# Token-shift mix of the final batch rebuilt from pre-scaled previous rows, with the tail of the Scalar and Vector streams reordered around it

A Trainium2 kernel in raw Bass, reviewed for correctness before it was run.

## The reference

~~~python
import numpy as np
import jax
import jax.numpy as jnp
def _softmax(x, axis=-1):
    return jax.nn.softmax(x, axis=axis)
def _gelu(x):
    return jax.nn.gelu(x, approximate=True)
def _silu(x):
    return jax.nn.silu(x)
def _sigmoid(x):
    return jax.nn.sigmoid(x)
def _layernorm(x, axis=-1, eps=1e-05):
    m = jnp.mean(x, axis=axis, keepdims=True)
    v = jnp.var(x, axis=axis, keepdims=True)
    return (x - m) / jnp.sqrt(v + eps)
def _scatter_add(tgt, idx, src, axis=0):
    return tgt.at[idx].add(src)
def _segment_sum(src, seg, n):
    return jax.ops.segment_sum(src, seg, n)
kernel_name = 'mk_flamingo_gated_d1_seqx_r4_4faa87'
def setup_inputs(seed: int=0):
    np.random.seed(seed)
    _w = jnp.asarray
    def _rec_inputs():
        import jax
        import jax.numpy as jnp
        _rk = jax.random.key(seed)
        x = 7.22e-05 + 1 * jax.random.normal(jax.random.fold_in(_rk, 1), (8, 512, 256), jnp.float32)
        _lenS = 512 - jax.random.randint(jax.random.fold_in(_rk, 7), (8,), 0, max(1, 512 // 4) + 1, jnp.int32)
        _lenS2 = 512 - jax.random.randint(jax.random.fold_in(_rk, 8), (8,), 0, max(1, 512 // 4) + 1, jnp.int32)
        _ctx_1024P = jax.random.normal(jax.random.fold_in(_rk, 11), (8, 16, 256), jnp.float32)
        _ctx_1024c = jax.random.dirichlet(jax.random.fold_in(_rk, 511), 0.3 * jnp.ones((16,), jnp.float32), (8, 512))
        _ctx_1024t = jnp.einsum('bsk,bkd->bsd', _ctx_1024c, _ctx_1024P)
        _ctx_1024t = _ctx_1024t * jax.lax.rsqrt(jnp.mean(jnp.square(_ctx_1024t)) + 1e-12) * 0.953939
        ctx_1024 = 4.13588e-05 + 0.999923 * (_ctx_1024t + 0.3 * jax.random.normal(jax.random.fold_in(_rk, 611), (8, 512, 256), jnp.float32))
        _g = jax.random.normal(jax.random.fold_in(_rk, 9001), (2, 1), jnp.float32)
        _g = jnp.sign(_g) * jnp.maximum(jnp.abs(_g), 1.0) + (_g == 0) * 1.0
        g_xattn = _g[0]
        g_ffn = _g[1]
        return (x, ctx_1024, g_xattn, g_ffn)
    x, ctx_1024, g_xattn, g_ffn = _rec_inputs()
    def _L0_xattn_setup():
        import jax, jax.numpy as jnp
        import numpy as np
        B, T, D, H = (4, 512, 256, 1024)
        S = 64
        EPS = 1e-05
        def _layer_norm(x, gamma, beta):
            mu = jnp.mean(x, axis=-1, keepdims=True)
            var = jnp.mean(jnp.square(x - mu), axis=-1, keepdims=True)
            return (x - mu) * jax.lax.rsqrt(var + EPS) * gamma + beta
        def _aft_local(emb, wq, bq, wk, bk, wv, bv, wo, bo, pos_bias):
            q = emb @ wq + bq
            k = emb @ wk + bk
            v = emb @ wv + bv
            idx = jnp.arange(T)
            mask = (jnp.abs(idx[:, None] - idx[None, :]) < S).astype(pos_bias.dtype)
            w = pos_bias * mask
            max_k = jnp.max(k, axis=1, keepdims=True)
            max_w = jnp.max(w, axis=1, keepdims=True)
            ek = jnp.exp(k - max_k)
            ew = jnp.exp(w - max_w)
            num = jnp.einsum('tj,bjd->btd', ew, ek * v)
            den = jnp.einsum('tj,bjd->btd', ew, ek)
            y = jax.nn.sigmoid(q) * num / den
            return y @ wo + bo
        key = jax.random.key(seed)
        ks = jax.random.split(key, 16)
        sd = 0.02
        return {'x': jax.random.normal(ks[0], (B, T, D), jnp.float32), 'pos_encod': jax.random.normal(ks[1], (B, T, D), jnp.float32), 'wq': jax.random.normal(ks[2], (D, D), jnp.float32) * sd, 'bq': jnp.zeros((D,), jnp.float32), 'wk': jax.random.normal(ks[3], (D, D), jnp.float32) * sd, 'bk': jnp.zeros((D,), jnp.float32), 'wv': jax.random.normal(ks[4], (D, D), jnp.float32) * sd, 'bv': jnp.zeros((D,), jnp.float32), 'wo': jax.random.normal(ks[5], (D, D), jnp.float32) * sd, 'bo': jnp.zeros((D,), jnp.float32), 'pos_bias': jax.random.normal(ks[6], (T, T), jnp.float32) * sd, 'gamma': jnp.ones((D,), jnp.float32), 'beta': jnp.zeros((D,), jnp.float32), 'w1': jax.random.normal(ks[7], (D, H), jnp.float32) * sd, 'b1': jnp.zeros((H,), jnp.float32), 'w2': jax.random.normal(ks[8], (H, D), jnp.float32) * sd, 'b2': jnp.zeros((D,), jnp.float32)}
    _L0_xattn_all = _L0_xattn_setup()
    _L0_xattn_in = {k: v for k, v in _L0_xattn_all.items() if k in ('wq', 'bq', 'wk', 'bk', 'wv', 'bv', 'wo', 'bo', 'pos_bias', 'gamma', 'beta', 'w1', 'b1', 'w2', 'b2')}
    del _L0_xattn_all
    def _L0_ffn_setup():
        import jax, jax.numpy as jnp
        import numpy as np
        DIM = 256
        def _reference_tuple_inner(x, W_r, W_k, W_v, mu_r, mu_k):
            B, T, C = x.shape
            x_prev = jnp.concatenate([jnp.zeros((B, 1, C), x.dtype), x[:, :-1, :]], axis=1)
            xr = mu_r * x + (1.0 - mu_r) * x_prev
            xk = mu_k * x + (1.0 - mu_k) * x_prev
            r = jax.nn.sigmoid(jnp.einsum('btc,dc->btd', xr, W_r))
            k = jnp.einsum('btc,dc->btd', xk, W_k)
            k_act = jnp.square(jax.nn.relu(k))
            out = r * jnp.einsum('btc,dc->btd', k_act, W_v)
            new_state = x[:, -1, :]
            return (out, new_state)
        key = jax.random.key(seed)
        ks = jax.random.split(key, 6)
        B, T, C = (8, 512, DIM)
        x = jax.random.normal(ks[0], (B, T, C), dtype=jnp.float32)
        s = 1.0 / np.sqrt(C)
        W_r = jax.random.uniform(ks[1], (C, C), jnp.float32, -s, s)
        W_k = jax.random.uniform(ks[2], (C, C), jnp.float32, -s, s)
        W_v = jax.random.uniform(ks[3], (C, C), jnp.float32, -s, s)
        mu_r = jax.random.uniform(ks[4], (C,), jnp.float32)
        mu_k = jax.random.uniform(ks[5], (C,), jnp.float32)
        return {'x': x, 'W_r': W_r, 'W_k': W_k, 'W_v': W_v, 'mu_r': mu_r, 'mu_k': mu_k}
    _L0_ffn_all = _L0_ffn_setup()
    _L0_ffn_in = {k: v for k, v in _L0_ffn_all.items() if k in ('W_r', 'W_k', 'W_v', 'mu_r', 'mu_k')}
    del _L0_ffn_all
    return {'x': x, 'ctx_1024': ctx_1024, 'g_xattn': g_xattn, 'g_ffn': g_ffn, 'L0_xattn_wq': _L0_xattn_in['wq'], 'L0_xattn_bq': _L0_xattn_in['bq'], 'L0_xattn_wk': _L0_xattn_in['wk'], 'L0_xattn_bk': _L0_xattn_in['bk'], 'L0_xattn_wv': _L0_xattn_in['wv'], 'L0_xattn_bv': _L0_xattn_in['bv'], 'L0_xattn_wo': _L0_xattn_in['wo'], 'L0_xattn_bo': _L0_xattn_in['bo'], 'L0_xattn_pos_bias': _L0_xattn_in['pos_bias'], 'L0_xattn_gamma': _L0_xattn_in['gamma'], 'L0_xattn_beta': _L0_xattn_in['beta'], 'L0_xattn_w1': _L0_xattn_in['w1'], 'L0_xattn_b1': _L0_xattn_in['b1'], 'L0_xattn_w2': _L0_xattn_in['w2'], 'L0_xattn_b2': _L0_xattn_in['b2'], 'L0_ffn_W_r': _L0_ffn_in['W_r'], 'L0_ffn_W_k': _L0_ffn_in['W_k'], 'L0_ffn_W_v': _L0_ffn_in['W_v'], 'L0_ffn_mu_r': _L0_ffn_in['mu_r'], 'L0_ffn_mu_k': _L0_ffn_in['mu_k']}
def reference(x, ctx_1024, g_xattn, g_ffn, L0_xattn_wq, L0_xattn_bq, L0_xattn_wk, L0_xattn_bk, L0_xattn_wv, L0_xattn_bv, L0_xattn_wo, L0_xattn_bo, L0_xattn_pos_bias, L0_xattn_gamma, L0_xattn_beta, L0_xattn_w1, L0_xattn_b1, L0_xattn_w2, L0_xattn_b2, L0_ffn_W_r, L0_ffn_W_k, L0_ffn_W_v, L0_ffn_mu_r, L0_ffn_mu_k):
    import jax
    import jax.numpy as jnp
    def _L0_xattn_ref(x, pos_encod, wq, bq, wk, bk, wv, bv, wo, bo, pos_bias, gamma, beta, w1, b1, w2, b2):
        import jax, jax.numpy as jnp
        import numpy as np
        B, T, D, H = (4, 512, 256, 1024)
        S = 64
        EPS = 1e-05
        def _layer_norm(x, gamma, beta):
            mu = jnp.mean(x, axis=-1, keepdims=True)
            var = jnp.mean(jnp.square(x - mu), axis=-1, keepdims=True)
            return (x - mu) * jax.lax.rsqrt(var + EPS) * gamma + beta
        def _aft_local(emb, wq, bq, wk, bk, wv, bv, wo, bo, pos_bias):
            q = emb @ wq + bq
            k = emb @ wk + bk
            v = emb @ wv + bv
            idx = jnp.arange(T)
            mask = (jnp.abs(idx[:, None] - idx[None, :]) < S).astype(pos_bias.dtype)
            w = pos_bias * mask
            max_k = jnp.max(k, axis=1, keepdims=True)
            max_w = jnp.max(w, axis=1, keepdims=True)
            ek = jnp.exp(k - max_k)
            ew = jnp.exp(w - max_w)
            num = jnp.einsum('tj,bjd->btd', ew, ek * v)
            den = jnp.einsum('tj,bjd->btd', ew, ek)
            y = jax.nn.sigmoid(q) * num / den
            return y @ wo + bo
        emb = x + pos_encod
        attn = _aft_local(emb, wq, bq, wk, bk, wv, bv, wo, bo, pos_bias)
        a = _layer_norm(attn + emb, gamma, beta)
        ff = jax.nn.relu(a @ w1 + b1) @ w2 + b2
        return _layer_norm(ff + a, gamma, beta)
    def _L0_ffn_ref(x, W_r, W_k, W_v, mu_r, mu_k):
        import jax, jax.numpy as jnp
        import numpy as np
        DIM = 256
        def _reference_tuple_inner(x, W_r, W_k, W_v, mu_r, mu_k):
            B, T, C = x.shape
            x_prev = jnp.concatenate([jnp.zeros((B, 1, C), x.dtype), x[:, :-1, :]], axis=1)
            xr = mu_r * x + (1.0 - mu_r) * x_prev
            xk = mu_k * x + (1.0 - mu_k) * x_prev
            r = jax.nn.sigmoid(jnp.einsum('btc,dc->btd', xr, W_r))
            k = jnp.einsum('btc,dc->btd', xk, W_k)
            k_act = jnp.square(jax.nn.relu(k))
            out = r * jnp.einsum('btc,dc->btd', k_act, W_v)
            new_state = x[:, -1, :]
            return (out, new_state)
        return _reference_tuple_inner(x, W_r, W_k, W_v, mu_r, mu_k)[0]
    x = x + jnp.tanh(g_xattn[0]) * _L0_xattn_ref(_layernorm(x, axis=-1), ctx_1024, L0_xattn_wq, L0_xattn_bq, L0_xattn_wk, L0_xattn_bk, L0_xattn_wv, L0_xattn_bv, L0_xattn_wo, L0_xattn_bo, L0_xattn_pos_bias, L0_xattn_gamma, L0_xattn_beta, L0_xattn_w1, L0_xattn_b1, L0_xattn_w2, L0_xattn_b2)
    x = x + jnp.tanh(g_ffn[0]) * _L0_ffn_ref(_layernorm(x, axis=-1), L0_ffn_W_r, L0_ffn_W_k, L0_ffn_W_v, L0_ffn_mu_r, L0_ffn_mu_k)
    return x
_drawn_inputs = setup_inputs
def setup_inputs(seed=0):
    import zlib
    import numpy as np
    out = dict(_drawn_inputs(seed))
    spreads = {'L0_xattn_bq': (0.0, 0.8),
     'L0_xattn_bk': (0.0, 2.0),
     'L0_xattn_bv': (0.0, 0.8),
     'L0_xattn_bo': (0.0, 0.409),
     'L0_xattn_gamma': (1.0, 0.2),
     'L0_xattn_beta': (0.0, 0.1),
     'L0_xattn_b1': (0.0, 0.449),
     'L0_xattn_b2': (0.0, 0.1)}
    factors = {'L0_xattn_wq': 8.0,
     'L0_xattn_wk': 8.0,
     'L0_xattn_wv': 6.059,
     'L0_xattn_wo': 5.14,
     'L0_xattn_pos_bias': 34.888,
     'L0_ffn_W_r': 5.358,
     'L0_ffn_mu_r': 8.0}
    for name, (base, spread) in spreads.items():
        noise = np.random.default_rng([zlib.crc32(name.encode()), seed]).standard_normal(out[name].shape)
        drawn = base * np.exp(spread * noise) if base else spread * noise
        out[name] = jnp.asarray(drawn.astype(out[name].dtype))
    for name, factor in factors.items():
        out[name] = (out[name] * factor).astype(out[name].dtype)
    return out
~~~

## The kernel before

This version passed the check below.

Parts that the change does not touch are left out, as marked.

~~~python
from contextlib import ExitStack
import concourse.bass as bass
from concourse import mybir
F32 = mybir.dt.float32
F32R = mybir.dt.float32r
ALU = mybir.AluOpType
ACT = mybir.ActivationFunctionType
AX_X = mybir.AxisListType.X
P = 128
BATCH = 8
T = 512
D = 256
H = 1024
BAND = 64
EPS = 1e-5
TT = T // P
DC = D // P
HC = H // P
NQ = HC // 2
PAIR = 1024
HD = 6
WIN = 2 * P
FAR = 64 + TT
FIRST_DVE = 2
SQ = 32
NB = P // SQ
FIRST_EK = 2
FIRST_MID = 1
FIRST_EMB = 3
NU = 8
C_BQ, C_BK, C_GAMMA, C_BETA, C_MUR, C_MUK, C_B1 = range(0, 7 * DC, DC)
C_GX = C_B1 + HC
C_GF = C_GX + 1
NVEC = C_GF + 1
# ... lines 35 to 38 left out
def flamingo_gated_block(nc, A_x, A_ctx, A_vec, A_rows, A_far, A_pos, A_wk, A_wq, A_wv, A_wo,
                         A_w1, A_w2, A_fk, A_fr, A_fv, out):
    ctx = ExitStack()
    with ctx:
        def sb(name, cols, dt=F32):
            return ctx.enter_context(nc.sbuf_tensor(name, [P, cols], dt))[:, :]
        def sem(name):
            return ctx.enter_context(nc.semaphore(name))
# ... lines 47 to 101 left out
        UNIT_STAGE = [0, 1, 0, 1, 2, 3, 2, 3]
        KINDS = ("head", "mid", "ff", "fin")
        VE = {"head": 2, "mid": 2, "ff": 1, "fin": 2}
# ... lines 105 to 112 left out
        ps = ctx.enter_context(nc.psum_tensor("ps", [P, 4 * PAIR], F32))
# ... lines 114 to 158 left out
                                                           sem("ff_half_done"))
        x_beta_done, scaled_done, x1_done = sem("x_beta_done"), sem("scaled_done"), sem("x1_done")
        fin_turned, xn_t_done, delta_done = sem("fin_turned"), sem("xn_t_done"), sem("delta_done")
        xk_done, xr_done, mu_k_done, mu_r_done = sem("xk_done"), sem("xr_done"), sem("mu_k_done"), sem("mu_r_done")
        xk_hi_done, xk_lo_done, xr_hi_done, xr_lo_done = (sem("xk_hi_done"), sem("xk_lo_done"), sem("xr_hi_done"),
                                                              sem("xr_lo_done"))
        fk_done, fr_done, fv_done = sem("fk_done"), sem("fr_done"), sem("fv_done")
        relu_k_done, sq_done, sq_hi_done, sq_lo_done, tanh_r_done = (sem("relu_k_done"), sem("sq_done"), sem("sq_hi_done"),
                                                                   sem("sq_lo_done"), sem("tanh_r_done"))
        gated_done, out_done = sem("gated_done"), sem("out_done")
        ek_landed, sums_landed, mid_landed, emb_landed, fin_landed = (sem("ek_landed"), sem("sums_landed"), sem("mid_landed"),
                                                                      sem("emb_landed"), sem("fin_landed"))
        room_filled, key_room_filled = sem("room_filled"), sem("key_room_filled")
        log_done, guess_done, inverse_done = sem("log_done"), sem("guess_done"), sem("inverse_done")
        key_room, sum_room, mid_room, emb_room, fin_room = (
            nc.dram_tensor(f"{k}_room", [P * n], F32, kind="Internal").ap()
            for k, n in (("key", PAIR), ("sum", DC * SQ), ("mid", PAIR), ("emb", PAIR), ("fin", PAIR)))
        last_norm_dve, last_sq_lo = sem("last_norm_dve"), sem("last_sq_lo")
        def after(eng, s, count):
            if not isinstance(count, int) or count > 0:
                eng.wait_ge(s, count)
        def most(count, top):
            return min(count, top) if isinstance(count, int) else count
        def has(n):
            return not isinstance(n, int) or 0 <= n < BATCH
        def f32(ap):
            return ap.bitcast(F32)
        def tile(ap, a, n=D):
            return ap[:, a * n:(a + 1) * n]
        def low(eng, dst, src, hi, ready, count, done):
            eng.wait_ge(ready, count)
            eng.tensor_tensor(dst, src, f32(hi), ALU.subtract).then_inc(done, 1)
        def xk_low(eng, n):
            low(eng, xk_lo, xk, xk_hi, xk_hi_done, DC * (n + 1), xk_lo_done)
        def xr_split(n):
            return (ew_hi, ew_lo) if n >= BATCH - 3 else (ev_hi, ev_lo)
        def xr_low(eng, n):
# ... lines 196 to 204 left out
        fin_blocks, fin_square = xk, out_sb
        def by_squares(ap):
            return ap.rearrange("p (a x j) -> p x a j", a=NB, j=SQ)
        def by_columns(ap):
            return ap.rearrange("p (x a j) -> p x a j", a=NB, j=SQ)
        def keys_moved(n):
# ... lines 211 to 253 left out
        FIRST_LOG = 2
# ... lines 255 to 263 left out
            if is_last(n) and q >= 2:
                eng.wait_ge(*((v_done, BATCH) if q == 2 else (wo_done, BATCH)))
            else:
                after(eng, w2_done, NQ * n + q - 1)
        def relu_pair(n, q):
            if is_last(n):
                return (0, 2, 1, 0)[q]
            if n == 0:
                return (0, 2, 0, 1)[q]
            return (0, 2, 1, 0)[q] if n == BATCH - 2 else (0, 2, 0, 0)[q]
        def value_pair(n):
            return 1 if n <= BATCH - 3 else 0
        def half(ap, h):
            return ap[:, PAIR // 2 * h:PAIR // 2 * (h + 1)]
        def chunk(ap, h, c):
            return half(ap, h)[:, D * c:D * (c + 1)]
        def xn_half(h, shift):
            return xn_t.rearrange("p (c t) -> p c t", c=DC)[:, :, 2 * P * h + shift:2 * P * (h + 1) + shift]
        last_delta_t, last_xk_t, last_xr_t, last_y = hid[0], hid[1], gate_q, y
        def fin_tiles(n):
            return TT - 1 if n == BATCH - 2 else TT // 2
        def x1_of(n):
            return emb[BATCH % 2] if is_last(n) else x1
        def run_steps(eng, step):
            for n in range(1, BATCH):
                step(n, n % 2)
        def ew_window(j):
            return pair(3)[:, j * WIN:j * WIN + width(j)]
        def band(ap, j):
            return ap[:, j * WIN:j * WIN + width(j)]
        block = ctx.enter_context(nc.Block())
        def rows_of(a, n):
            return a.rearrange("b (a p) d -> p b a d", p=P)[:, bass.ds(n, 1)]
        W1_UNITS = (2, 3)
        SQUARES = {0: (A_wk, A_wq), 1: (A_wv, A_wo), 6: (A_fk, A_fr), 7: (A_fv,)}
        def load_unit(eng, u):
            dst = stage[UNIT_STAGE[u]]
# ... lines 301 to 313 left out
        def _(sp):
# ... lines 315 to 326 left out
            def store(n):
                sp.wait_ge(out_done, n + 1)
                sp.dma_start(rows_of(out, n), out_sb.rearrange("p (b a d) -> p b a d", b=1, a=TT)).then_inc(out_stored, 16)
            def to_room(room, blocks):
# ... lines 331 to 351 left out
            def spread_mid(n):
# ... lines 353 to 355 left out
                sp.wait_ge(room_filled, mid_stored(n))
                sp.wait_ge(hid_lo_done, 2 * NQ * n)
                from_room(mid_square, mid_room, mid_landed)
            def store_emb(n):
# ... lines 360 to 379 left out
            load_unit(sp, 0)
            sp.dma_start(vec, A_vec).then_inc(vec_landed, 16)
            load_x(1)
            load_ctx(1, 1)
# ... lines 384 to 429 left out
            for h in range(2):
                sp.wait_ge(out_done, BATCH + h)
                sp.dma_start(rows_of(out, BATCH - 1)[:, :, 2 * h:2 * h + 2],
                             half(last_y, h).rearrange("p (b a d) -> p b a d", b=1, a=2)).then_inc(out_stored, 16)
            sp.wait_ge(out_stored, 16 * (BATCH + 1))
        @block.gpsimd
        def _(pool):
            def stats(kind, n):
# ... lines 438 to 449 left out
                if kind != "ff":
                    pool.wait_ge(rs_done[kind], n + 1)
                    pool.tensor_tensor(nmr[kind], nm[kind], rs[kind], ALU.mult).then_inc(nmr_done[kind], 1)
            def with_row(dst, src, row, op, done):
                r = row.rearrange("p (o d) -> p o d", o=1).to_broadcast([P, TT, D])
                pool.tensor_tensor(dst.rearrange("p (a d) -> p a d", a=TT), src.rearrange("p (a d) -> p a d", a=TT), r, op
                                   ).then_inc(done, 1)
            def add_row(ap, row, done):
                with_row(ap, ap, row, ALU.add, done)
            def scale_a(n, p):
# ... lines 460 to 465 left out
            def unit_low(u):
                pool.wait_ge(w_hi_done, u + 1)
                pool.tensor_tensor(w_lo[u], stage[UNIT_STAGE[u]], f32(w_hi[u]), ALU.subtract).then_inc(w_lo_done[u], 1)
            def emb_plus_bo(n, p):
                pool.wait_ge(emb_turned, emb_turns(n))
# ... lines 471 to 528 left out
            def step(i, p):
# ... lines 530 to 537 left out
                    emb_square_low(pool, d)
                if has(d):
                    emb_plus_bo(d, 1 - p)
                pool.wait_ge(xr_done, DC * (a + 1))
                y_low(pool, i)
                xk_low(pool, a)
                xr_low(pool, a)
                if has(e):
                    stats("head", e)
                stats("mid", i)
                sq_low(pool, a)
                if has(e):
                    make_emb(pool, e, p)
                scale_a(i, p)
                x_plus_beta(b)
                if has(d):
                    ek_low(pool, d)
                if is_last(i):
                    finish_a(i, p)
                stats("ff", b)
                stats("fin", b)
            run_steps(pool, step)
            def last_stats(kind, h):
                mvs = mv[kind].rearrange("p (a s) -> p s a", s=2)
                cols = slice(2 * h, 2 * h + 2)
                pool.wait_ge(mv_done[kind], TT * (BATCH - 1) + 2 * h + 2)
                pool.wait_ge(rs_done[kind] if kind == "ff" else nmr_done[kind], BATCH - 1)
                pool.tensor_tensor(ve[kind][:, cols], mvs[:, 1][:, cols], eps_col[:, cols], ALU.add).then_inc(ve_done[kind], 1)
                if kind == "fin":
                    pool.tensor_tensor(nm[kind][:, cols], mvs[:, 0][:, cols], minus_one[:, cols], ALU.mult
                                       ).then_inc(ve_done[kind], 1)
                pool.wait_ge(ve_done[kind], VE[kind] * (BATCH - 1 + h + 1))
                pool.wait_ge(*((norm_done["fin"], TT * (BATCH - 1)) if kind == "fin" else (x1_done, TT * (BATCH - 1))))
                pool.tensor_tensor(rs[kind][:, cols], ve[kind][:, cols], minus_half[:, cols], ALU.pow
                                   ).then_inc(rs_done[kind], 1)
                if kind == "fin":
                    pool.wait_ge(rs_done[kind], BATCH + h)
# ... lines 575 to 586 left out
            pool.wait_ge(sq_hi_done, BATCH)
            pool.tensor_tensor(half(sq_lo, 0), half(last_xk_t, 0), f32(half(sq_hi, 0)), ALU.subtract).then_inc(sq_lo_done, 1)
        @block.vector
        def _(dve):
# ... lines 591 to 606 left out
            def emb_low(n):
                dve.wait_ge(emb_hi_done, n + 1)
                dve.tensor_tensor(emb_lo, pair(0), f32(emb_hi), ALU.subtract).then_inc(emb_lo_done, 1)
            def key_max(n, src=1):
                dve.wait_ge(k_done, n + 1)
# ... lines 612 to 650 left out
            def keys_low(n):
                dve.wait_ge(ek_hi_done, n + 1)
                dve.tensor_tensor(ek_lo, pair(0), f32(ek_hi), ALU.subtract).then_inc(ek_lo_done, 1)
            def weigh_values(n):
                dve.wait_ge(val_done, n + 1)
# ... lines 656 to 660 left out
            def turn_key_squares(n):
# ... lines 662 to 664 left out
                for c in range(DC):
                    dve.transpose(ek_blocks.rearrange("p (b x c i) -> p c b x i", b=NB, x=TT, c=DC)[:, c],
                                  tile(ek_of(n), c, T).rearrange("p (x b i) -> p b x i", x=TT, b=NB)).then_inc(ek_turned, 1)
            def turn_squares(blocks, src, done):
                for c in range(DC):
                    dve.transpose(blocks.rearrange("p (b c x j) -> p c b x j", b=NB, x=TT, c=DC)[:, c],
                                  src.rearrange("p (x c b i) -> p c b x i", c=DC, x=TT, b=NB)[:, c]).then_inc(done, 1)
            def turn_mid_squares(n):
                dve.wait_ge(norm_done["mid"], TT * (n + 1))
# ... lines 674 to 688 left out
            def unit_low(u):
# ... lines 690 to 692 left out
                if u in W1_UNITS:
                    k = u - W1_UNITS[0]
                    dve.scalar_tensor_tensor(out=lo, in0=raw, scalar=vec[:, C_GAMMA + k:C_GAMMA + k + 1], in1=hi,
                                             op0=ALU.mult, op1=ALU.subtract).then_inc(w_lo_done[u], 1)
                else:
                    dve.tensor_tensor(lo, raw, hi, ALU.subtract).then_inc(w_lo_done[u], 1)
            def sums_low(n, part):
                dve.wait_ge(sums_hi_done, 2 * n + part + 1)
                r = sums_r[part]
                raw = sums_raw if part == 0 and n >= FIRST_EK else bank(2, part, D)
                dve.tensor_tensor(r[64:FAR], raw[64:FAR], f32(r)[64:FAR], ALU.subtract).then_inc(sums_lo_done, 1)
            def gate_den(n, c):
                dve.wait_ge(den_done, DC * n + c + 1)
# ... lines 706 to 897 left out
            dve.tensor_scalar(gates[:, 1:2], gates[:, 2:3], 0.5, None, ALU.mult).then_inc(dve_const, 1)
            dve.tensor_scalar(one_less_mu, vec[:, C_MUR:C_MUR + 2 * DC], -1.0, 1.0, ALU.mult, ALU.add).then_inc(dve_const, 1)
            keys_low(1)
            weigh_values(1)
# ... lines 902 to 1000 left out
            def last_sum(h):
                dve.wait_ge(ff_half_done, BATCH + h)
                dve.wait_ge(a_rows_done, BATCH)
                dve.wait_ge(norm_done["mid"], TT * BATCH)
                dve.tensor_tensor(half(res, h), bank(3, h), half(a_rows[b % 2], h), ALU.add).then_inc(ff_sum_done, 1)
            def last_row_stats(kind, h, src):
                dve.wait_ge(mv_done[kind], TT * b)
# ... lines 1008 to 1021 left out
            def last_scale(h):
                dve.wait_ge(mv_done["ff"], TT * (BATCH - 1) + 2 * h + 2)
                dve.wait_ge(res_done, b)
                for t in (2 * h, 2 * h + 1):
                    dve.scalar_tensor_tensor(out=tile(x1_of(b), t), in0=tile(res, t), scalar=mv["ff"][:, 2 * t:2 * t + 1],
                                             in1=gamma_t, op0=ALU.subtract, op1=ALU.mult).then_inc(scaled_done, 1)
            def last_finish(h):
                dve.wait_ge(rs_done["ff"], BATCH + h)
                dve.wait_ge(x_beta_done, BATCH)
                for t in (2 * h, 2 * h + 1):
                    dve.wait_ge(scaled_done, TT * b + t + 1)
                    dve.scalar_tensor_tensor(out=tile(x1_of(b), t), in0=tile(x1_of(b), t), scalar=rs["ff"][:, t:t + 1],
                                             in1=tile(x_beta, t), op0=ALU.mult, op1=ALU.add).then_inc(x1_done, 1)
            def last_normalise(h):
                dve.wait_ge(mid_turned, mid_turns(BATCH - 1))
                dve.wait_ge(a_scaled_done, BATCH)
                dve.wait_ge(fin_turned, DC * b)
                dve.wait_ge(nmr_done["fin"], BATCH + h)
                t = 2 * h + 1
                dve.tensor_scalar(tile(norm, t), tile(x1_of(b), t), rs["fin"][:, t:t + 1], nmr["fin"][:, t:t + 1],
                                  ALU.mult, ALU.add).then_inc(last_norm_dve, 1)
            def last_difference(h):
                dve.wait_ge(xn_t_done, DC * (BATCH - 1) + h + 1)
                dve.wait_ge(hid_lo_done, 2 * NQ * BATCH)
                dve.tensor_tensor(half(last_delta_t, h).rearrange("p (c t) -> p c t", c=DC), xn_half(h, 1), xn_half(h, 0),
                                  ALU.subtract).then_inc(delta_done, 1)
            def last_mix(dst, mu, h, done):
                dve.wait_ge(delta_done, h + 1)
                for c in range(DC):
                    dve.scalar_tensor_tensor(out=chunk(dst, h, c), in0=chunk(last_delta_t, h, c),
                                             scalar=vec[:, mu + c:mu + c + 1], in1=xn_half(h, 0)[:, c], op0=ALU.mult, op1=ALU.add
                                             ).then_inc(done, 1)
            def last_mix_k(h):
                last_mix(last_xk_t, C_MUK, h, xk_done)
            def last_mix_r(h):
                dve.wait_ge(den_read, DC * BATCH)
                last_mix(last_xr_t, C_MUR, h, xr_done)
            def last_xk_low(h):
                dve.wait_ge(xk_hi_done, DC * (BATCH - 1) + h + 1)
                dve.tensor_tensor(half(xk_lo, h), half(last_xk_t, h), f32(half(xk_hi, h)), ALU.subtract
                                  ).then_inc(xk_lo_done, 1)
            def last_xr_low(h):
                dve.wait_ge(xr_hi_done, BATCH + h)
                dve.tensor_tensor(half(xr_lo, h), half(last_xr_t, h), f32(half(xr_hi, h)), ALU.subtract
                                  ).then_inc(xr_lo_done, 1)
            def last_square(h):
                dve.wait_ge(relu_k_done, BATCH + h)
                dve.tensor_tensor(half(last_xk_t, h), half(last_xk_t, h), bank(1, h), ALU.mult).then_inc(sq_done, 1)
            def last_gate(h):
                dve.wait_ge(fv_done, BATCH + h)
                dve.wait_ge(tanh_r_done, BATCH + h)
                dve.scalar_tensor_tensor(out=half(last_y, h), in0=half(last_y, h), scalar=1.0, in1=bank(3, h),
                                         op0=ALU.add, op1=ALU.mult).then_inc(gated_done, 1)
            def last_out(h):
                dve.wait_ge(gated_done, BATCH + h)
                dve.scalar_tensor_tensor(out=half(last_y, h), in0=half(last_y, h), scalar=gates[:, 1:2],
                                         in1=half(x1_of(b), h), op0=ALU.mult, op1=ALU.add).then_inc(out_done, 1)
            hidden_low(b, 2)
            hidden_low(b, 3)
            mix_k(a)
            mix_r(a)
            last_sum(0)
            last_ff_stats(0)
            last_scale(0)
            last_finish(0)
            last_fin_stats(0)
            last_sum(1)
            last_ff_stats(1)
            last_scale(1)
            last_normalise(0)
            last_finish(1)
            square(a)
            last_fin_stats(1)
            last_difference(0)
            last_normalise(1)
            last_mix_k(0)
            sq_low(dve, a)
            last_xk_low(0)
            last_mix_r(0)
            last_difference(1)
            last_mix_k(1)
            last_xr_low(0)
            last_xk_low(1)
            last_mix_r(1)
            last_square(0)
            last_xr_low(1)
            gate_ffn(a)
            last_square(1)
            make_out(a)
            dve.wait_ge(sq_hi_done, BATCH + 1)
            dve.tensor_tensor(half(sq_lo, 1), half(last_xk_t, 1), f32(half(sq_hi, 1)), ALU.subtract).then_inc(last_sq_lo, 1)
            for h in range(2):
                last_gate(h)
                last_out(h)
        @block.scalar
        def _(act):
            def normalise_tile(kind, src, a):
                act.activation(tile(x_in if kind == "head" else norm, a), tile(src, a), ACT.Identity, bias=nmr[kind][:, a:a + 1],
                               scale=rs[kind][:, a:a + 1]).then_inc(norm_done[kind], 1)
            def normalise(kind, n, src):
                if kind == "head":
                    after(act, emb_done, n)
# ... lines 1124 to 1133 left out
            def unit_high(u):
                act.wait_ge(unit_landed[u], unit_count(u))
                n = unit_cols[u]
                if u in W1_UNITS:
                    k = u - W1_UNITS[0]
                    act.activation(w_hi[u][:, :n], stage[UNIT_STAGE[u]][:, :n], ACT.Identity,
                                   scale=vec[:, C_GAMMA + k:C_GAMMA + k + 1]).then_inc(w_hi_done, 1)
                else:
                    act.activation(w_hi[u][:, :n], stage[UNIT_STAGE[u]][:, :n], ACT.Copy).then_inc(w_hi_done, 1)
            def emb_high(n):
                if n < FIRST_EMB:
                    act.wait_ge(emb_turned, n + 1)
                    act.activation(emb_hi, pair(0), ACT.Copy).then_inc(emb_hi_done, 1)
                else:
                    act.wait_ge(v_done, n)
                    act.wait_ge(emb_landed, emb_moved(n))
                    act.activation(by_columns(emb_hi), by_squares(emb_square), ACT.Copy).then_inc(emb_hi_done, 1)
            def spread_first_keys():
                act.wait_ge(ek_turned, FIRST_EK + DC)
# ... lines 1153 to 1182 left out
            def guess(n):
                for c in range(DC):
                    act.wait_ge(den_done, DC * n + c + 1)
                    act.activation(tile(y, c, T), bank(1, c), ACT.Ln, scale=2.0).then_inc(log_done, 1)
                for c in range(DC):
                    act.wait_ge(log_done, logs(n) + c + 1)
                    act.activation(tile(y, c, T), tile(y, c, T), ACT.Exp, scale=-1.0).then_inc(guess_done, 1)
            def ek_high(n):
                after(act, wo_done, n)
                if n < FIRST_EK:
                    act.wait_ge(ek_turned, n + 1)
                    act.activation(ek_hi, pair(0), ACT.Copy).then_inc(ek_hi_done, 1)
                else:
                    act.wait_ge(ek_landed, keys_moved(n))
                    act.activation(by_columns(ek_hi), by_squares(ek_square), ACT.Copy).then_inc(ek_hi_done, 1)
            def sums_high(n, part):
                if part == 0 and n >= FIRST_EK:
# ... lines 1200 to 1204 left out
                if part == 0:
                    after(act, den_done, DC * n)
                act.activation(sums_r[part][0:FAR], raw[0:FAR], ACT.Copy).then_inc(sums_hi_done, 1)
            def ev_high(n):
                act.wait_ge(ev_done, n + 1)
                after(act, fv_done, n - 2)
                act.activation(ev_hi, val, ACT.Copy).then_inc(ev_hi_done, 1)
            def turned_copy(n):
                after(act, xr_done, DC * n)
                if n < BATCH - 2:
                    act.wait_ge(fin_landed, fin_moved(n))
                for c in range(DC):
                    o = c * (T + 1) + 1
                    if n == BATCH - 2:
                        act.wait_ge(fin_turned, DC * n + c + 1)
                        act.activation(xn_t[:, o:o + T], bank(2, c), ACT.Copy).then_inc(xn_t_done, 1)
                    else:
                        act.activation(by_columns(xn_t[:, o:o + T]), by_squares(fin_square)[:, TT * c:TT * (c + 1)], ACT.Copy
                                       ).then_inc(xn_t_done, 1)
            def scaled_copy(n, out, mu, done):
                for c in range(DC):
                    scale = vec[:, mu + c:mu + c + 1]
                    if n == BATCH - 2:
                        act.activation(tile(out, c, T), bank(2, c), ACT.Copy, scale=scale).then_inc(done, 1)
                    else:
                        act.activation(by_columns(tile(out, c, T)), by_squares(fin_square)[:, TT * c:TT * (c + 1)], ACT.Copy,
                                       scale=scale).then_inc(done, 1)
            def scaled_copies(n):
                act.wait_ge(vec_landed, 16)
# ... lines 1234 to 1238 left out
            def mixed_high(n):
                for c in range(DC):
                    act.wait_ge(xk_done, DC * n + c + 1)
                    act.activation(tile(xk_hi, c, T), tile(xk, c, T), ACT.Copy).then_inc(xk_hi_done, 1)
            def mixed_r_high(n):
                act.wait_ge(xr_done, DC * (n + 1))
                act.wait_ge(num_done, min(DC * (n + 3), DC * BATCH))
                if n >= BATCH - 3:
                    act.wait_ge(fr_done, n)
                act.activation(xr_split(n)[0], xr, ACT.Copy).then_inc(xr_hi_done, 1)
            def relu_k(n):
                act.wait_ge(fk_done, n + 1)
                act.wait_ge(xk_lo_done, n + 1)
                act.activation(xk, pair(k_pair(n)), ACT.Relu).then_inc(relu_k_done, 1)
            def tanh_r(n):
                act.wait_ge(fr_done, n + 1)
                act.activation(xr, pair(2), ACT.Tanh, scale=0.5).then_inc(tanh_r_done, 1)
            def square_high(n):
                act.wait_ge(sq_done, n + 1)
                act.wait_ge(num_done, most(DC * (n + 3), DC * BATCH))
                if n < BATCH - 3:
                    act.wait_ge(fr_done, n + 1)
                act.activation(sq_hi, xk, ACT.Copy).then_inc(sq_hi_done, 1)
            def y_high(n):
                act.wait_ge(y_done, DC * (n + 1))
# ... lines 1264 to 1304 left out
            act.wait_ge(vec_landed, 16)
            act.activation(neg_bq, vec[:, C_BQ:C_BQ + DC], ACT.Copy, scale=-1.0).then_inc(act_const, 1)
            act.activation(half_bq, vec[:, C_BQ:C_BQ + DC], ACT.Copy, scale=0.5).then_inc(act_const, 1)
            act.activation(gates[:, 0:1], vec[:, C_GX:C_GX + 1], ACT.Tanh).then_inc(act_const, 1)
            act.activation(gates[:, 2:3], vec[:, C_GF:C_GF + 1], ACT.Tanh).then_inc(act_const, 1)
            unit_high(1)
            for u in range(2):
# ... lines 1312 to 1321 left out
            for j in range(TT):
                act.wait_ge(pos_turned, j // 2 + 1)
                act.activation(band(ew_hi, j), ew_window(j), ACT.Copy).then_inc(ew_hi_done, 1)
            ek_high(0)
            act.wait_ge(far_turned, 1)
            act.activation(far_c[0:FAR], bank(1, 1)[0:FAR], ACT.Copy).then_inc(far_hi_done, 1)
            sums_high(0, 0)
            normalise("head", 1, x_in)
            act.activation(tile_rows, far_in[:, 0:TT * FAR], ACT.Copy).then_inc(tile_rows_done, 1)
            ev_high(0)
            unit_high(2)
            unit_high(3)
            emb_high(1)
            sums_high(0, 1)
            act.activation(xk, pair(0), ACT.Copy).then_inc(emb_raw_done, 1)
            unit_high(4)
            unit_high(5)
# ... lines 1339 to 1412 left out
                square_high(a)
                normalise("mid", i, res)
                tanh_r(a)
                a_high(i)
                hidden_high(i, 0)
                hidden_high(i, 1)
                hidden_high(i, 2)
                normalise("fin", b, x1)
            run_steps(act, step)
            a, b = BATCH - 2, BATCH - 1
            def last_normalise(h):
                act.wait_ge(mid_turned, mid_turns(BATCH - 1))
                act.wait_ge(a_scaled_done, BATCH)
                act.wait_ge(fin_turned, DC * b)
                act.wait_ge(nmr_done["fin"], BATCH + h)
                t = 2 * h
                act.activation(tile(norm, t), tile(x1_of(b), t), ACT.Identity, bias=nmr["fin"][:, t:t + 1],
                               scale=rs["fin"][:, t:t + 1]).then_inc(norm_done["fin"], 1)
            def last_turned_copy(h):
                act.wait_ge(xr_done, DC * b)
                act.wait_ge(fin_turned, DC * (BATCH - 1) + h + 1)
                act.activation(xn_half(h, 1), bank(3, h).rearrange("p (c t) -> p c t", c=DC), ACT.Copy).then_inc(xn_t_done, 1)
            def last_xk_high(h):
                act.wait_ge(fk_done, b)
                act.wait_ge(xk_done, DC * (b + h + 1))
                act.activation(half(xk_hi, h), half(last_xk_t, h), ACT.Copy).then_inc(xk_hi_done, 1)
            def last_xr_high(h):
                act.wait_ge(ff_half_done, BATCH + 1)
                act.wait_ge(xr_done, DC * (b + h + 1))
                act.activation(half(xr_hi, h), half(last_xr_t, h), ACT.Copy).then_inc(xr_hi_done, 1)
            def last_relu_k(h):
                act.wait_ge(fk_done, BATCH + h)
                act.wait_ge(xk_lo_done, BATCH + h)
                act.activation(half(last_xk_t, h), bank(1, h), ACT.Relu).then_inc(relu_k_done, 1)
            def last_square_high(h):
                act.wait_ge(fv_done, b)
                act.wait_ge(sq_done, BATCH + h)
                act.activation(half(sq_hi, h), half(last_xk_t, h), ACT.Copy).then_inc(sq_hi_done, 1)
            def last_tanh_r(h):
                act.wait_ge(y_lo_done, BATCH)
                act.wait_ge(fr_done, BATCH + h)
                act.activation(half(last_y, h), bank(2, h), ACT.Tanh, scale=0.5).then_inc(tanh_r_done, 1)
            hidden_high(b, 3)
            turned_copy(a)
            scaled_copies(a)
            mixed_high(a)
            mixed_r_high(a)
            relu_k(a)
            last_normalise(0)
            square_high(a)
            last_turned_copy(0)
            tanh_r(a)
            last_normalise(1)
            last_xk_high(0)
            last_turned_copy(1)
            last_xr_high(0)
            last_relu_k(0)
            last_xk_high(1)
            last_tanh_r(0)
            last_xr_high(1)
            last_square_high(0)
            last_relu_k(1)
            last_tanh_r(1)
            last_square_high(1)
        @block.tensor
        def _(pe):
            def mm(o, s, m, start, stop):
                return pe.matmul(o, s, m, start=start, stop=stop, skip_group_check=True)
            def turn(dst, src, done, by_chunk=False):
                for c in range(DC):
                    for a in range(TT):
                        last = pe.transpose(bank(dst, c)[:, a * P:(a + 1) * P],
                                            src[:, D * a + c * P:D * a + (c + 1) * P], ident)
                    if by_chunk or c == DC - 1:
                        last.then_inc(done, 1)
            def turn_back(dst, src, done):
                for a in range(TT):
                    for c in range(DC):
                        last = pe.transpose(tile(pair(dst), a)[:, c * P:(c + 1) * P],
                                            src[:, T * c + a * P:T * c + (a + 1) * P], ident)
                last.then_inc(done, 1)
            def unit(u, k):
                return w_hi[u][:, 512 * k:512 * (k + 1)], w_lo[u][:, 512 * k:512 * (k + 1)]
            def channels_out(dst, w, act_hi, act_lo, lo_ready, lo_count, done, hi_ready=None, hi_count=0):
                hi, lo = w
                for k in range(DC):
# ... lines 1499 to 1505 left out
                for c in range(DC):
                    for k in range(DC):
                        last = mm(bank(dst, c), hi[:, D * k + c * P:D * k + (c + 1) * P], tile(act_lo, k, T),
                                  False, k == DC - 1)
                last.then_inc(done, 1)
            def rows_out(dst, w, act_hi, act_lo, lo_ready, lo_count, done, half_done=None, between=None, split=False,
                         before_low=None):
                hi, lo = w
# ... lines 1514 to 1527 left out
                if half_done is None and not split:
# ... lines 1529 to 1531 left out
                    pe.wait_ge(lo_ready, lo_count)
                    low_part(range(TT)).then_inc(done, 1)
                else:
                    high_part(range(TT // 2))
# ... lines 1536 to 1541 left out
                    high_part(range(TT // 2, TT))
                    low_part(range(TT // 2, TT)).then_inc(done, 1)
            def relus_read(count):
                after(pe, hid_lo_done, 2 * count)
# ... lines 1546 to 1562 left out
            def near(dst, c, part, ew, first=False):
                for j in range(TT):
                    o = bank(dst, c)[:, window(j):window(j) + width(j)]
                    for w in ew:
                        mm(o, part[:, D * j + c * P:D * j + (c + 1) * P], band(w, j),
                           first and j == 0 and w is ew[0], False)
            def weigh(n, part, dst, hi, lo, lo_ready, done, between=None, ahead=None):
                near(dst, 0, hi, (ew_hi, ew_lo), True)
                if part == 0:
# ... lines 1572 to 1597 left out
                for c in range(DC):
                    mm(bank(dst, c), sums_r[part][0:FAR, c * P:(c + 1) * P], far_c[0:FAR], False, True).then_inc(done, 1)
            def weigh_first():
                pe.wait_ge(ew_lo_done, TT)
# ... lines 1602 to 1614 left out
            def fold_beta(m):
# ... lines 1616 to 1618 left out
                return last
            def channels_and_beta(dst, w, m, done):
                hi, lo = w
                for k in range(DC):
# ... lines 1623 to 1925 left out
_SHAPE = (BATCH, T, D)
def kernel(x, ctx_1024, g_xattn, g_ffn, L0_xattn_wq, L0_xattn_bq, L0_xattn_wk, L0_xattn_bk, L0_xattn_wv, L0_xattn_bv,
# ... lines 1928 to 1952 left out
    for name, a in named.items():
        a = np.ascontiguousarray(a)
        arrays[f"in_{name}"] = a
        args.append(nc.dram_tensor(f"in_{name}", a.shape, mybir.dt.from_np(a.dtype), kind="ExternalInput").ap())
    args.append(nc.dram_tensor("out_0", _SHAPE, F32, kind="ExternalOutput").ap())
# ... lines 1958 to 1961 left out
~~~

## The change

For the last batch, the token-shift mix no longer copies the normalised rows out of PSUM, forms a difference and then mixes. ScalarE writes `(1 - mu) * x_prev` for k and for r straight from the transposed bank, and VectorE finishes each mix with one `mu * x + prev` that reads the same bank. This drops the two difference instructions and shortens the chain from the final transpose to the FFN matmuls. The tail order and one GpSimd wait are adjusted so that the two engines interleave better.

~~~diff
--- before.py
+++ after.py
@@ -173,8 +173,9 @@
         key_room, sum_room, mid_room, emb_room, fin_room = (
             nc.dram_tensor(f"{k}_room", [P * n], F32, kind="Internal").ap()
             for k, n in (("key", PAIR), ("sum", DC * SQ), ("mid", PAIR), ("emb", PAIR), ("fin", PAIR)))
         last_norm_dve, last_sq_lo = sem("last_norm_dve"), sem("last_sq_lo")
+        prev_zero, prev_k_done, prev_r_done = sem("prev_zero"), sem("prev_k_done"), sem("prev_r_done")
         def after(eng, s, count):
             if not isinstance(count, int) or count > 0:
                 eng.wait_ge(s, count)
         def most(count, top):
@@ -278,9 +279,14 @@
         def chunk(ap, h, c):
             return half(ap, h)[:, D * c:D * (c + 1)]
         def xn_half(h, shift):
             return xn_t.rearrange("p (c t) -> p c t", c=DC)[:, :, 2 * P * h + shift:2 * P * (h + 1) + shift]
-        last_delta_t, last_xk_t, last_xr_t, last_y = hid[0], hid[1], gate_q, y
+        last_xk_t, last_xr_t, last_y = hid[1], gate_q, y
+        prev_r_rows = (a_rows[BATCH % 2], hid[0])
+        def prev_k(h, c, shift):
+            return xn_half(h, shift)[:, c]
+        def prev_r(h, c, shift):
+            return prev_r_rows[c][:, 2 * P * h + shift:2 * P * (h + 1) + shift]
         def fin_tiles(n):
             return TT - 1 if n == BATCH - 2 else TT // 2
         def x1_of(n):
             return emb[BATCH % 2] if is_last(n) else x1
@@ -552,8 +558,9 @@
                 x_plus_beta(b)
                 if has(d):
                     ek_low(pool, d)
                 if is_last(i):
+                    pool.wait_ge(out_done, i - 1)
                     finish_a(i, p)
                 stats("ff", b)
                 stats("fin", b)
             run_steps(pool, step)
@@ -1039,24 +1046,20 @@
                 dve.wait_ge(nmr_done["fin"], BATCH + h)
                 t = 2 * h + 1
                 dve.tensor_scalar(tile(norm, t), tile(x1_of(b), t), rs["fin"][:, t:t + 1], nmr["fin"][:, t:t + 1],
                                   ALU.mult, ALU.add).then_inc(last_norm_dve, 1)
-            def last_difference(h):
-                dve.wait_ge(xn_t_done, DC * (BATCH - 1) + h + 1)
-                dve.wait_ge(hid_lo_done, 2 * NQ * BATCH)
-                dve.tensor_tensor(half(last_delta_t, h).rearrange("p (c t) -> p c t", c=DC), xn_half(h, 1), xn_half(h, 0),
-                                  ALU.subtract).then_inc(delta_done, 1)
-            def last_mix(dst, mu, h, done):
-                dve.wait_ge(delta_done, h + 1)
-                for c in range(DC):
-                    dve.scalar_tensor_tensor(out=chunk(dst, h, c), in0=chunk(last_delta_t, h, c),
-                                             scalar=vec[:, mu + c:mu + c + 1], in1=xn_half(h, 0)[:, c], op0=ALU.mult, op1=ALU.add
+            def last_mix(dst, mu, prev, h, ready, done):
+                for c in range(DC):
+                    dve.wait_ge(ready, DC * h + c + 1)
+                    dve.scalar_tensor_tensor(out=chunk(dst, h, c), in0=tile(bank(3, h), c),
+                                             scalar=vec[:, mu + c:mu + c + 1], in1=prev(h, c, 0), op0=ALU.mult, op1=ALU.add
                                              ).then_inc(done, 1)
             def last_mix_k(h):
-                last_mix(last_xk_t, C_MUK, h, xk_done)
+                dve.wait_ge(hid_lo_done, 2 * NQ * BATCH)
+                last_mix(last_xk_t, C_MUK, prev_k, h, prev_k_done, xk_done)
             def last_mix_r(h):
                 dve.wait_ge(den_read, DC * BATCH)
-                last_mix(last_xr_t, C_MUR, h, xr_done)
+                last_mix(last_xr_t, C_MUR, prev_r, h, prev_r_done, xr_done)
             def last_xk_low(h):
                 dve.wait_ge(xk_hi_done, DC * (BATCH - 1) + h + 1)
                 dve.tensor_tensor(half(xk_lo, h), half(last_xk_t, h), f32(half(xk_hi, h)), ALU.subtract
                                   ).then_inc(xk_lo_done, 1)
@@ -1084,26 +1087,26 @@
             last_ff_stats(0)
             last_scale(0)
             last_finish(0)
             last_fin_stats(0)
+            for ap in prev_r_rows:
+                dve.memset(ap[:, 0:1], 0.0).then_inc(prev_zero, 1)
             last_sum(1)
             last_ff_stats(1)
             last_scale(1)
             last_normalise(0)
             last_finish(1)
             square(a)
             last_fin_stats(1)
-            last_difference(0)
+            last_mix_k(0)
+            last_mix_r(0)
             last_normalise(1)
-            last_mix_k(0)
+            last_xk_low(0)
             sq_low(dve, a)
-            last_xk_low(0)
-            last_mix_r(0)
-            last_difference(1)
             last_mix_k(1)
             last_xr_low(0)
+            last_mix_r(1)
             last_xk_low(1)
-            last_mix_r(1)
             last_square(0)
             last_xr_low(1)
             gate_ffn(a)
             last_square(1)
@@ -1427,12 +1430,20 @@
                 act.wait_ge(nmr_done["fin"], BATCH + h)
                 t = 2 * h
                 act.activation(tile(norm, t), tile(x1_of(b), t), ACT.Identity, bias=nmr["fin"][:, t:t + 1],
                                scale=rs["fin"][:, t:t + 1]).then_inc(norm_done["fin"], 1)
-            def last_turned_copy(h):
+            def last_prev_k(h):
                 act.wait_ge(xr_done, DC * b)
                 act.wait_ge(fin_turned, DC * (BATCH - 1) + h + 1)
-                act.activation(xn_half(h, 1), bank(3, h).rearrange("p (c t) -> p c t", c=DC), ACT.Copy).then_inc(xn_t_done, 1)
+                for c in range(DC):
+                    k = C_MUK - C_MUR + c
+                    act.activation(prev_k(h, c, 1), tile(bank(3, h), c), ACT.Copy, scale=one_less_mu[:, k:k + 1]
+                                   ).then_inc(prev_k_done, 1)
+            def last_prev_r(h):
+                act.wait_ge(prev_zero, 2)
+                for c in range(DC):
+                    act.activation(prev_r(h, c, 1), tile(bank(3, h), c), ACT.Copy, scale=one_less_mu[:, c:c + 1]
+                                   ).then_inc(prev_r_done, 1)
             def last_xk_high(h):
                 act.wait_ge(fk_done, b)
                 act.wait_ge(xk_done, DC * (b + h + 1))
                 act.activation(half(xk_hi, h), half(last_xk_t, h), ACT.Copy).then_inc(xk_hi_done, 1)
@@ -1458,16 +1469,18 @@
             mixed_high(a)
             mixed_r_high(a)
             relu_k(a)
             last_normalise(0)
+            last_prev_k(0)
             square_high(a)
-            last_turned_copy(0)
+            last_prev_r(0)
+            last_xk_high(0)
+            last_normalise(1)
             tanh_r(a)
-            last_normalise(1)
-            last_xk_high(0)
-            last_turned_copy(1)
+            last_prev_k(1)
             last_xr_high(0)
             last_relu_k(0)
+            last_prev_r(1)
             last_xk_high(1)
             last_tanh_r(0)
             last_xr_high(1)
             last_square_high(0)
~~~

## The check

The check is the build for the chip, then a run in the instruction-level simulator with its race detector on. The run must end, and the outputs must be finite and agree with the reference within bounds. The ways it can end:

A. it passes
B. a data race: two accesses to the same memory (SBUF, PSUM or DRAM) that nothing orders, a PSUM bank conflict among them
C. a semaphore race: a wait that different increments can meet, or an increment or clear that is not ordered with a wait and can change what the wait sees
D. deadlock or hang: instructions wait on each other for ever, whether the build finds the cycle, the simulator stops, or the run times out
E. NaN or inf turns up in an output or on the way
F. wrong values: finite, but they differ from the reference by more than the check allows
G. a read of memory that was never written or still holds another tile's data, or an access out of bounds
H. the build refuses the kernel: no space, an operand or instruction that the hardware rules do not allow, or a check of the builder such as low-precision accumulation
I. the chip stops the program with an error

## The review, before the run

**PSUM bank (3,h), the place to trust least.**
- PE writes it with the final transposes. ScalarE waits `fin_turned, DC * (BATCH - 1) + h + 1` (15, then 16). VectorE follows through `prev_k_done` and `prev_r_done`, so write before read is ordered.
- The two readers are not ordered with each other. `last_mix` for c=0 needs only `prev_k_done >= 1`, while ScalarE may still read chunk 1 of that bank. `last_prev_r(0)` can also overlap `last_mix_k(0)`.
- The Trainium skill's PSUM page says that even reads by two engines in one bank and quadrant collide on silicon. For the simulator this is no data hazard unless its detector counts read pairs.
- The passing version probably has the same shape. `ew_window(j)` puts two windows in one bank, ScalarE signals `ew_hi_done` per window, and the low part presumably reads the same window from PSUM.
- The next PE write there is the last `fv`, which needs `sq_hi_done` from `last_square_high`. That follows `last_square(0)`, which is after `last_mix_r(1)` on VectorE. `last_prev_r(1)` precedes `last_square_high(0)` on ScalarE. Safe.

**Buffers reused for `prev_r_rows`.**
- `a_rows[0]` holds batch 6. Its visible kind of reader is the ff sum on VectorE, earlier in that stream. Batch 7 uses `a_rows[1]`.
- `hid[0]` is cleared without a `hid_lo_done` wait. However, `last_sum(0)` has waited `ff_half_done >= 8`, and PE can reach that only after the final hidden low parts.
- ScalarE writes both only after `prev_zero >= 2`; two memsets supply exactly 2.

**`xn_t`.**
- Old readers are released by `xr_done >= DC * b = 14`, as before.
- Half 0 writes columns 1..256 and reads 0..255. Half 1 writes 257..512 and reads 256..511. Each chunk has T+1 = 513 columns, and the zero column stays intact. `prev_r` has the same geometry, with column 0 from the memset.

**Counts.**
- `prev_k_done` and `prev_r_done` reach 4; waits are 1..4.
- `xk_done` and `xr_done` still go 14, 16, 18.
- Nothing now raises `xn_t_done` past 14 or raises `delta_done`. Their visible last-batch waiters are removed with them. A hidden PE wait on either would hang, but `sq_hi_done` makes one unnecessary.

**Deadlock, the ScalarE tail.**
- `last_prev_k(0)` now precedes `square_high(a)`. This hangs only if PE puts the high part of batch 6's `fv` before the half-0 transpose.
- The old VectorE order already forced that transpose before the `fv` low part. The normalised rows are also ready before `square(a)`, so transpose first is the natural order. The hidden PE code leaves some doubt.
- The ScalarE work before the half-1 transpose's consumer is otherwise the same set as before.
- `last_mix_r(1)` waits for `last_prev_r(1)`, behind `last_relu_k(0)`. Old `last_xk_low(1)` already sat behind that relu, so no new cycle appears.

**Deadlock, GpSimd.**
- `pool.wait_ge(out_done, i - 1)` is `out_done >= 6` at i=7, met by `make_out(5)`.
- After it come `finish_a` and the ff and fin statistics of batch 6.
- `x1` is a single buffer except for the last batch, so VectorE must finish `make_out(5)` before it overwrites `x1` for batch 6. `make_out(5)` therefore cannot need those statistics. No cycle.

**Order dependences lost by reordering.**
- `tanh_r(a)` still precedes `last_xr_high(0)`, which gates the reuse of bank (2,h).
- `sq_low(dve, a)` still precedes `last_mix_k(1)`.

**Values and operands.**
- `one_less_mu` has 2*DC columns, r first. `C_MUK - C_MUR + c` gives 2 and 3 for k; `c` gives 0 and 1 for r. ScalarE's read is ordered through `xr_done`, because the mixes run after the constant on VectorE.
- `mu*x + (1-mu)*prev` is the reference formula in fp32.
- Each mix has one PSUM input and matching [128, 256] shapes. `Copy` with a per-partition scale is already used in `scaled_copy`.

Chances: A 70, B 10, C 1, D 12, E 1, F 3, G 2, H 1, I 0.

Forecast: A

## The result

The version failed with a data race.

~~~text
PsumBankConflict: PSUM bank conflict (core 0): DVE READ(ps) and the earlier Activation READ(ps) both use PSUM bank 6, partitions 0-31, and nothing orders them: the earlier instruction is Activation instruction #435 and engine DVE is only synchronized with Activation instructions through #431. Two engines may not access one 2048-byte PSUM bank within the same 32-partition quadrant at the same time, reads included and whether or not their bytes overlap (here partitions 0-127 on Activation and 0-127 on DVE): the bank is one single-ported RAM per partition and the hardware does not arbitrate. On trn2 the NEFF runs to completion and NRT reports TRAINIUM_NC_ERROR_TYPE_PSUM_COLLISION (NRT_EXEC_COMPLETED_WITH_ERR, code 1004), a colliding read can return corrupted data and a colliding Activation or DVE write is mostly dropped; measured for every pairing of a PE write, an Activation read or write and a DVE read or write in one block, clean across quadrants and across banks. Order the two with a semaphore wait, or put them on different banks. (neuron-cc's scheduler fences such pairs, in a pass concourse does not run; Tile serializes the accesses to each PSUM bank.)
Prior Instruction I-3433 : ACT Activation out=[dt.float32@hid0_set+1:[[1024, 128], [1, 256]]] in=[dt.float32@ps_set+3328:[[4096, 128], [1, 256]], 0, dt.float32@one_less_mu_set+1:[[4, 128], [1, 1]], 0] func=ActivationFunctionType.Copy  update:S[prev_r_done]++1
Current Instruction I-2430 : DVE TensorScalarPtr wait:S[prev_k_done]>=1 out=[dt.float32@hid1_set:[[1024, 128], [1, 256]]] in=[dt.float32@ps_set+3072:[[4096, 128], [1, 256]], dt.float32@vec_set+10:[[22, 128], [1, 1]], dt.float32@xn_t_set:[[1026, 128], [1, 256]]] op0=AluOpType.mult reverse0=False op1=AluOpType.add reverse1=False apply_transpose=False is_tensor_scalar_addr=False is_scalar_tensor_tensor=True is_tensor_tensor_scan=False negate_second_output=False  update:S[xk_done]++1
~~~

## Why

**The two instructions.** Both sides read `bank(3, 0)`. The DVE operand starts at `ps_set+3072`, and 3072 / 512 = 6, so this is bank 6. The Activation operand at `ps_set+3328` is the second 256-column chunk of the same bank.

- The Activation instruction raises `prev_r_done`, writes `hid0_set+1` and scales by `one_less_mu_set+1`. With `prev_r_rows = (a_rows[BATCH % 2], hid[0])` and `scale=one_less_mu[:, c:c + 1]`, that is `last_prev_r(0)` at c=1.
- The DVE instruction waits `prev_k_done>=1`, uses `vec_set+10` (`C_MUK` is 10) and writes `hid1_set`. That is `last_mix_k(0)` at c=0.

**Why nothing orders them.** The only new wait in front of the DVE read is `dve.wait_ge(ready, DC * h + c + 1)` with `prev_k_done`, so 1 at h=0, c=0. That value is met by the first increment of `last_prev_k(0)`.

ScalarE then runs, in code order:
1. `last_prev_k(0)` c=1;
2. `square_high(a)`;
3. `last_prev_r(0)` c=0;
4. `last_prev_r(0)` c=1.

Counting back from #435 for the last of these gives #434, #433, #432, and #431 for `last_prev_k(0)` c=0. That agrees with "only synchronized with Activation instructions through #431".

So three ScalarE reads of bank 6 (#432, #434, #435) are unordered against this DVE read. The message names one. By the code, bank 7 has the same shape: `last_mix_k(1)` waits for `prev_k_done` 3, while `last_prev_k(1)` c=1 and all of `last_prev_r(1)` may still be reading.

The wait is correct for the data it was written for, the `prev_k` row. It says nothing about the bank, which two engines now read. Before the change, in the code shown, ScalarE alone read the last batch's transposed rows, in `last_turned_copy`, and VectorE worked from `xn_t` in SBUF.

**Lines with no part in the reported conflict.** These are the two memsets and `prev_zero`, the `pool.wait_ge(out_done, i - 1)`, the move of `hid_lo_done` into `last_mix_k`, and the unequal source chunks. Disjoint columns do not help, as the message says.

**Smallest repair, not run.** No repair is shown. One candidate is a wait at the head of `last_mix_k(h)`:

`dve.wait_ge(prev_r_done, DC * (h + 1))`

`last_prev_r(h)` follows `last_prev_k(h)` in the ScalarE stream, so this places every visible ScalarE read of the transposed rows in `bank(3, h)` before the first DVE read of those rows. `last_mix_r(h)` comes later on VectorE and is covered too. This is a real ordering and does more than quiet the detector.

At h=0 the wait can be met. `square_high(a)` needs `square(a)`, and `last_prev_r(0)` needs the memsets; both stand before `last_mix_k(0)` on VectorE.

At h=1, `last_prev_r(1)` sits behind `last_xr_high(0)` and `last_relu_k(0)`. Their visible VectorE inputs, `last_mix_r(0)` and `last_xk_low(0)`, also precede `last_mix_k(1)`. The PE side of `fk_done` is left out above. Moving `last_prev_r(1)` directly after `last_prev_k(1)` would take that dependence away, also not run.

**Not settled.** The message does not say whether the two reads overlapped in simulated time. No run shows whether bank 7 would be reported next, whether the rest of the version would pass, or what the added wait costs in time.

## On a chip

It can do harm on a chip: the Trainium skill's page "PSUM — Partial Sum Buffer" reports ScalarE-read against VectorE-read on one bank and quadrant raising `PSUM_COLLISION` in every execute measured with overlapping streams, with colliding readers mostly getting wrong data. Here the wait lets VectorE start while ScalarE is free to read the next chunk of the same bank. Whether the two overlap in a given execute depends on timing that no run above shows.

## The review in hindsight

The review named the exact pair, "`last_prev_r(0)` can also overlap `last_mix_k(0)`", and stated the rule that reads collide, yet forecast A. The wrong step was "For the simulator this is no data hazard unless its detector counts read pairs", together with "The passing version probably has the same shape".

The support for that second sentence was how the low part of `ew_window(j)` "presumably reads" PSUM, in lines left out. An assumption about unseen code was set against a stated hardware rule.

The visible tail gave that assumption no support. `last_relu_k(h)` and `last_square(h)` both read `bank(1, h)`, one on each engine, and the second waits `relu_k_done, BATCH + h`. The old `last_turned_copy` was the only visible reader of the transposed rows in `bank(3, h)`. In this visible case the bank shared by the two engines is fenced, though `last_square` needs the Relu output anyway.

With the unordered pair already found, the count of waits was finished: `prev_k_done >= 1` covers one of four ScalarE reads of the bank. Case B should have carried most of the weight.

## What to carry to other kernels

When a change makes a second engine read a PSUM bank directly, list every access of that bank by each engine and check that a semaphore orders each cross-engine pair, reads against reads included and whatever the columns. A wait sized for the data (one chunk ready) need not cover the bank: compare the count waited for with the last access of the other engine. The Trainium skill's PSUM page gives the unit of ordering as bank and quadrant, and the run above shows the race detector applying it to two reads.
